# A change to a kernel

A Trainium2 kernel in raw Bass. Each change is traced through the code before it is run; then its result is given, and at the end why.

## The inputs

The reference program's inputs, by name, type and shape:

~~~text
x: float32 [2, 1024, 256]
ctx_1024: float32 [2, 77, 256]
mask_Bx1xS2_if1: int32 [2, 1, 77]
L0_attn_w_attn: float32 [256, 768]
L0_attn_b_attn: float32 [768]
L0_attn_w_proj: float32 [256, 256]
L0_attn_b_proj: float32 [256]
L0_xattn_Wq: float32 [256, 256]
L0_xattn_bq: float32 [256]
L0_xattn_Wk: float32 [256, 256]
L0_xattn_bk: float32 [256]
L0_xattn_Wv: float32 [256, 256]
L0_xattn_bv: float32 [256]
L0_xattn_Wo: float32 [256, 256]
L0_xattn_bo: float32 [256]
L0_ffn_centroids: float32 [8, 256]
L0_ffn_ln_g: float32 [8, 256]
L0_ffn_ln_b: float32 [8, 256]
L0_ffn_w1: float32 [8, 1024, 256]
L0_ffn_b1: float32 [8, 1024]
L0_ffn_w2: float32 [8, 256, 1024]
L0_ffn_b2: float32 [8, 256]
L1_attn_W_qkv: float32 [256, 3072]
L1_attn_b_qkv: float32 [3072]
L1_attn_W_out: float32 [1024, 256]
L1_attn_b_out: float32 [256]
L1_xattn_w_q: float32 [256, 256]
L1_xattn_b_q: float32 [256]
L1_xattn_w_k: float32 [256, 256]
L1_xattn_b_k: float32 [256]
L1_xattn_w_v: float32 [256, 256]
L1_xattn_b_v: float32 [256]
L1_xattn_w_o: float32 [256, 256]
L1_xattn_b_o: float32 [256]
L1_ffn_ln1_w: float32 [256]
L1_ffn_ln2_w: float32 [256]
L1_ffn_wq: float32 [256, 256]
L1_ffn_wk: float32 [256, 256]
L1_ffn_wv: float32 [256, 256]
L1_ffn_wo: float32 [256, 256]
L1_ffn_gate_w: float32 [8, 256]
L1_ffn_w1: float32 [8, 512, 256]
L1_ffn_w2: float32 [8, 256, 512]
L1_ffn_w3: float32 [8, 512, 256]
~~~

## The kernel

This version passes the check below. Parts that the changes do not touch are left out, as marked.

~~~python
import numpy as np
import concourse.bass as bass
from concourse import mybir
from contextlib import ExitStack
F32 = mybir.dt.float32
BF16 = mybir.dt.bfloat16
I32 = mybir.dt.int32
ALU = mybir.AluOpType
ACT = mybir.ActivationFunctionType
AX = mybir.AxisListType
B, S, D = 2, 1024, 256
T = B * S
P = 128
NT = T // P
KD = D // P
C = 256
NC = T // C
CT = C // P
SC = 77
HEADS = 16
E = 8
R = 256
# ... lines 23 to 59 left out
def wait(eng, sem, value):
    if not isinstance(value, int) or value > 0:
        eng.wait_ge(sem, value)
class Stage:
    def __init__(self, nc, name):
        self.nc, self.name, self.ctx, self.sems = nc, name, ExitStack(), []
    def __enter__(self):
        return self
    def __exit__(self, *_):
        if self.sems:
            self.nc.clear_and_free_semaphores(self.sems)
            self.nc.all_engine_barrier()
        self.ctx.close()
    def sb(self, name, shape, dt=F32):
        return self.ctx.enter_context(self.nc.sbuf_tensor(f"{self.name}_{name}", shape, dt))
    def ps(self, name, shape, dt=F32):
        return self.ctx.enter_context(self.nc.psum_tensor(f"{self.name}_{name}", shape, dt))
    def sem(self, name):
        self.sems.append(self.nc.alloc_semaphore(name=f"{self.name}_{name}"))
        return self.sems[-1]
    def block(self):
        return self.nc.Block()
def setup_stage(nc, G, x):
    with Stage(nc, "init") as st:
        filled, shaped, done = st.sem("filled"), st.sem("shaped"), st.sem("done")
        mS = st.sb("maskS", [P, P])
        mT = st.sb("maskT", [P, P])
        with st.block() as block:
            @block.sync
            def _(sp):
                sp.dma_start(G["X"][:], x.rearrange("(t p) d -> p t d", p=P)).then_inc(G["x_loaded"], 16)
# ... lines 91 to 108 left out
            def _(dve):
                dve.wait_ge(shaped, 5)
                dve.tensor_copy(G["identb"][:], G["ident"][:])
                dve.tensor_copy(G["maskS"][:], mS[:])
                dve.tensor_copy(G["maskT"][:], mT[:]).then_inc(done, 1)
def token_stage(nc, G, tag, *, norm, attn=None, resid=None, units=(), rope=False, wide=None,
# ... lines 115 to 123 left out
    NU = n_units + n_rot + n_rows_units
    SETS = [list(range(s, min(s + 4, n_units))) for s in range(0, n_units, 4)]
    NS = len(SETS)
    USET = len(SETS[0]) if SETS else 0
    RP = 4 if NU >= 4 else 2
# ... lines 129 to 176 left out
        loads, first_loads = [], []
# ... lines 178 to 272 left out
            def _(pool):
                if outs is None and not NS or wide is not None:
                    return
                def step(front, middle, back):
                    if back:
                        store_sets(pool, back)
                    if middle:
                        store_values(pool, middle)
                in_stages(pool, NC, step)
                all_stored(pool)
# ... lines 283 to 517 left out
def context_stage(nc, G, tag, ctxT, layers, mask, mask_out):
    W = B * SC
    NL = len(layers)
# ... lines 521 to 525 left out
        parts = [st.sb(f"parts{l}", [P, KD, 3, W], BF16) for l in range(NL)]
# ... lines 527 to 531 left out
        loaded, ready, stored, done = st.sem("loaded"), st.sem("ready"), st.sem("stored"), st.sem("done")
# ... lines 533 to 562 left out
            def _(pe):
                pe.wait_ge(loaded, n_loads)
                for l in range(NL):
                    for m in range(KD):
                        for k in range(KD):
                            pe.matmul(psK[l][m][:, 0:W], wks[l][:, k, m * P:(m + 1) * P], cT[:, k, :],
                                      start=(k == 0), stop=(k == KD - 1))
                    for b in range(B):
                        for k in range(KD):
                            mm = pe.matmul(psV[l][b][0:SC, 0:D], cT[:, k, b * SC:(b + 1) * SC], wvs[l][:, k, :],
                                           start=(k == 0), stop=(k == KD - 1))
                    mm.then_inc(ready, 1)
# ... lines 575 to 605 left out
Q_PARTS = (0, 0, 1, 1, 0, 2)
K_PARTS = (0, 1, 0, 1, 2, 0)
def spread(costs_front, costs_back, first):
    work, total = np.cumsum(costs_back[first:]), sum(costs_front)
    done = np.cumsum(costs_front)
    return [0] * first + [int(np.searchsorted(done, w / work[-1] * total * (1 + 1e-9), side="right")) for w in work]
def attention_stage(nc, G, tag, *, q, k, v, o, causal=False, cross=False, mask=None, sums=None):
    H, hd = 4, 16
    n_groups = (HEADS // H) * B
    KT = [(0, SC)] if cross else [(i * P, P) for i in range(S // P)]
    NK = SC if cross else S
    QT = S // P
    scale = float(hd) ** -0.5
# ... lines 619 to 622 left out
    NS = len(units1)
    ugs = [(qh, i, max(0, k0 - 512 * qh) if causal else 0) for qh in range(2) for i, (k0, _) in enumerate(KT)
           if not causal or k0 < 512 * (qh + 1)]
    NUG, NST = len(ugs), len(ugs) * H
    HALF = [ug[0] for ug in ugs].index(1) * H
    RING = 3
    VC = H * (hd + 1)
    VT = 1 if cross else QT
    n_turns = 1 if cross else 2
    TR = H * QT // n_turns
    if not cross:
        due = spread([(t + 1) * P if causal else S for t, _ in units1],
                     [512 - ugs[u // H][2] for u in range(NST)], 5)
        INVERT_AT = NS // 2 if causal else NS // 4
    with Stage(nc, tag) as st:
        qs = [st.sb(f"qs{p}", [P, 2, H, 512], BF16) for p in range(3)]
        ks = [st.sb(f"ks{p}", [P, H, SC] if cross else [P, 2, H, 512], BF16) for p in range(3)]
        vs = [st.sb(f"vs{p}", [P, VT, H, hd + 1]) for p in range(3)]
        pr = [st.sb(f"probs{r}", [P, H, 512]) for r in range(RING)]
        osb = [st.sb(f"osb{p}", [P, S]) for p in range(3)]
# ... lines 643 to 647 left out
            rec = st.sb("rec", [P, S])
        on = [st.sb(f"on{p}", [P, S]) for p in range(3)]
        if sums is not None:
            sm, inv = st.sb("sums", [P, H * S // P]), st.sb("inverses", [P, H * S // P])
        mx = st.sb("mx", [P, 2, H, QT // 2])
        neg = st.sb("neg", [TR, P])
        nres = st.sb("nres", [TR, P])
        nparts = [[st.sb(f"nparts{p}{w}", [TR, 3, P], BF16) for w in range(n_turns)] for p in range(3)]
        ps1 = [st.ps(f"rows{p}", [P, S]) for p in range(2)]
        ps2 = [st.ps(f"cols{p}", [P, 512]) for p in range(2)]
        psO = st.ps("out", [P, S])
        ld = [st.sem(f"loaded{p}") for p in range(3)]
        mld = [[st.sem(f"max_placed{p}{w}") for w in range(n_turns)] for p in range(3)]
        if sums is not None:
            sums_out, sums_in = st.sem("sums_out"), st.sem("sums_in")
            inv_out, inv_in = st.sem("inverses_out"), st.sem("inverses_in")
        ones_set = [st.sem("first_ones_set"), st.sem("other_ones_set")]
        out_zeroed = st.sem("out_zeroed")
        s_ready, s_free = st.sem("rows_ready"), st.sem("rows_free")
        mt_ready, mt_done, neg_ready = st.sem("max_turned"), st.sem("max_read"), st.sem("neg_ready")
        st_ready, ex_done, pv_done = st.sem("cols_ready"), st.sem("exp_done"), st.sem("pv_done")
        o_copied = st.sem("out_copied")
        o_turned, q_done, o_back = st.sem("out_turned"), st.sem("out_q_done"), st.sem("out_turned_back")
        n_st = 1 if cross else H
        rec_done, o_done = st.sem("sums_inverted"), st.sem("out_done")
        stored = [st.sem(f"stored{p}") for p in range(3)]
        n_ld = 2 * len(Q_PARTS) + (mask is not None) + 1
        with st.block() as block:
# ... lines 676 to 697 left out
                def exchange(g, p):
                    sp.wait_ge(o_copied, g + 1)
                    sp.dma_start(sums[0, p].rearrange("(h t) -> h t", h=H), osb[p][hd:P:32, :]).then_inc(sums_out, 16)
                    sp.wait_ge(sums_out, 16 * (g + 1))
                    sp.dma_start(sm[:], sums[0, p].rearrange("(p x) -> p x", p=P)).then_inc(sums_in, 16)
                    sp.wait_ge(rec_done, g + 1)
                    sp.dma_start(sums[1, p].rearrange("(p x) -> p x", p=P), inv[:]).then_inc(inv_out, 16)
                    sp.wait_ge(inv_out, 16 * (g + 1))
                    wait(sp, o_done, g)
                    for h in range(H):
                        sp.dma_start(rec[32 * h:32 * h + hd, :], sums[1, p, h * S:(h + 1) * S].partition_broadcast(hd)
                                     ).then_inc(inv_in, 16)
                def place(piece, w):
                    g, p, r = piece
                    sp.wait_ge(neg_ready, n_turns * g + w + 1)
                    for i in range(3):
                        dst = qs[p][K1 + i:K1 + i + 1]
                        dst = dst if n_turns == 1 else dst[:, w:w + 1]
                        sp.dma_start(dst.rearrange("p a h (t q) -> p (a h t) q", q=P),
                                     nparts[p][w][:, i, :]).then_inc(mld[p][w], 16)
# ... lines 718 to 810 left out
                def turn_max(front, w):
                    g = front[0]
                    pe.wait_ge(s_free, g * NS + (w + 1) * NS // n_turns)
                    part = (mx[:] if n_turns == 1 else mx[:, w:w + 1]).rearrange("p a h t -> p (a h t)")
                    pe.transpose(ps1[1 - cross][0:TR, 0:P], part, G["ident"][:]).then_inc(mt_ready, 1)
# ... lines 816 to 906 left out
            def _(act):
# ... lines 908 to 911 left out
                def step(front, back):
# ... lines 913 to 915 left out
                    for u in range(NST):
                        ug, h = u // H, u % H
                        qh, i, c0 = ugs[ug]
                        rows = KT[i][1]
# ... lines 920 to 922 left out
                        act.activation(pr[ug % RING][0:rows, h, c0:512], ps2[u % 2][0:rows, 0:512 - c0], ACT.Exp,
                                       scale=scale).then_inc(ex_done, 1)
                    act.wait_ge(pv_done, (g + 1) * NUG)
# ... lines 926 to 928 left out
                    else:
                        wait(act, o_done, g - 1)
                    act.activation(osb[p][:], psO[:], ACT.Copy).then_inc(o_copied, 1)
# ... lines 932 to 935 left out
            def _(dve):
# ... lines 937 to 940 left out
                dve.memset(G["tick"][:], 0.0).then_inc(ones_set[0], 1)
                dve.memset(psO[:], 0.0).then_inc(out_zeroed, 1)
                def invert_sums(g):
                    dve.wait_ge(sums_in, 16 * (g + 1))
                    wait(dve, inv_out, 16 * g)
                    dve.reciprocal(inv[:], sm[:]).then_inc(rec_done, 1)
                def divide(g):
# ... lines 948 to 952 left out
                    for a in range(2):
                        tiles = slice(QT // 2 * a, QT // 2 * (a + 1))
                        ins = dve.tensor_tensor(on_q[:, :, a], turned[:, tiles, :, 0:hd],
                                                inv_q[:, tiles].broadcast_to([P, QT // 2, H, hd]), ALU.mult)
                    ins.then_inc(q_done, 1)
                def negate_max(front, w):
                    g, p, r = front
                    wait(dve, mld[p][w], 16 * 3 * r)
                    dve.wait_ge(mt_ready, n_turns * g + w + 1)
                    dve.tensor_scalar(neg[:], ps1[1 - cross][0:TR, 0:P], -1.0, None, ALU.mult).then_inc(mt_done, 1)
                    dve.drain()
                    parts = nparts[p][w]
# ... lines 965 to 970 left out
                    dve.tensor_tensor(parts[:, 2, :], nres[:], parts[:, 1, :], ALU.subtract).then_inc(neg_ready, 1)
                def maxima(front, invert=None):
                    g, p, r = front
                    for s, (t, h) in enumerate(units1):
                        if invert is not None and s == INVERT_AT:
                            invert_sums(invert)
                        dve.wait_ge(s_ready, g * NS + s + 1)
                        if cross:
                            view = ps1[(s + cross) % 2][:].rearrange("p (a n) -> p a n", a=2)[:, :, 0:4 * SC]
                            dve.tensor_reduce(mx[:, :, h, :], view.rearrange("p a (b n) -> p a b n", b=4), AX.X,
                                              ALU.max).then_inc(s_free, 1)
                        else:
                            n = (t + 1) * P if causal else S
                            at = mx[:, t // 4, h, t % 4:t % 4 + 1]
                            dve.tensor_reduce(at, ps1[(s + cross) % 2][:, 0:n], AX.X, ALU.max).then_inc(s_free, 1)
                        if n_turns == 2 and s == NS // 2:
                            negate_max(front, 0)
                    negate_max(front, n_turns - 1)
                def step(front, back):
                    g = back[0] if back else 0
                    later = not isinstance(g, int) or g > 0
                    if front and cross:
                        maxima(front)
                        if later:
                            divide(g - 1)
                    elif front:
                        maxima(front, g - 1 if later else None)
                    elif cross:
                        divide(g - 1)
                        divide(g)
                    else:
# ... lines 1002 to 1007 stand in the diff
    QT = S // P
    HQ = QT // 2
    scale = float(hd) ** -0.5
    ROWS = 2 * HQ
    RING = QT
    NADD = 6
    added_at = (1, 1, 2, 3, 4, 4, 5, 6)
    with Stage(nc, tag) as st:
        qs = [st.sb(f"qs{p}", [P, S], BF16) for p in range(2)]
        ks = [st.sb(f"ks{p}", [P, S], BF16) for p in range(2)]
        qf = [st.sb(f"qf{p}", [P, S]) for p in range(2)]
        kf = [st.sb(f"kf{p}", [P, S]) for p in range(2)]
        nmx = [st.sb(f"nmx{p}", [P, S], BF16) for p in range(2)]
        vs = [st.sb(f"vs{p}", [P, QT, 2 * (hd + 1)]) for p in range(2)]
        onesb = st.sb("onesb", [P, P], BF16)
        pr = [st.sb(f"probs{r}", [P, 2, 512]) for r in range(RING)]
        part = [[st.sb(f"sums{w}{j}", [P, 2, 512]) for j in range(2)] for w in range(2)]
        lsb = st.sb("lsb", [P, 512])
        sm, inv = st.sb("sm", [P, 2, 8]), st.sb("inv", [P, 8])
        total = st.sb("total", [P, 8])
        rec = st.sb("rec", [P, 512])
        osb = [st.sb(f"osb{w}", [P, 512]) for w in range(2)]
        on = [st.sb(f"on{w}", [P, 512]) for w in range(2)]
        mxw, mx = st.sb("mxw", [P, 2, 2, HQ]), st.sb("mx", [P, 2, HQ])
        neg, nres = st.sb("neg", [ROWS, P]), st.sb("nres", [ROWS, P])
        nparts = [st.sb(f"nparts{w}", [ROWS, 3, P], BF16) for w in range(2)]
        psR = st.ps("rows", [P, 2, 512])
        psC = [st.ps(f"cols{i}", [P, 2, 512]) for i in range(2)]
        psO = [st.ps(f"out{w}", [P, 512]) for w in range(2)]
        ld = [st.sem(f"loaded{p}") for p in range(2)]
        vld = [st.sem(f"values_loaded{p}") for p in range(2)]
        mld = [[st.sem(f"max_placed{p}{w}") for w in range(2)] for p in range(2)]
        set_up, cast = st.sem("constants_set"), st.sem("cast")
        s_ready, s_free = st.sem("rows_ready"), st.sem("rows_free")
        mx_ready, mt_ready, mt_done = st.sem("max_ready"), st.sem("max_turned"), st.sem("max_read")
        neg_ready = st.sem("neg_ready")
        st_ready, ex_done, pv_done = st.sem("cols_ready"), st.sem("exp_done"), st.sem("pv_done")
        added, l_ready, l_copied = st.sem("exp_added"), st.sem("sums_ready"), st.sem("sums_copied")
        sums_out, sums_in = st.sem("sums_out"), st.sem("sums_in")
        inv_done, inv_out, rec_in = st.sem("sums_inverted"), st.sem("inverses_out"), st.sem("inverses_in")
        o_copied, o_done = st.sem("out_copied"), st.sem("out_done")
        stored = [st.sem(f"stored{w}") for w in range(2)]
        with st.block() as block:
            @block.sync
            def _(sp):
                def load_qk(front):
                    g, p, r = front
                    feats, cols = bass.ds(r * P, P), slice(p * S, (p + 1) * S)
                    wait(sp, st_ready, (g - 1) * 2 * QT)
                    sp.dma_start(kf[p][:], k[feats, cols]).then_inc(ld[p], 16)
                    sp.dma_start(qf[p][:], q[feats, cols]).then_inc(ld[p], 16)
                def load_v(front):
                    g, p, r = front
                    wait(sp, pv_done, (g - 1) * 2 * QT)
# ... lines 1062 to 1064 left out
                def place(piece, w):
                    g, p, r = piece
                    sp.wait_ge(neg_ready, 2 * g + w + 1)
                    for h in range(2):
                        for i in range(3):
                            sp.dma_start(nmx[p][64 * h + i:64 * h + i + 1, 512 * w:512 * (w + 1)].rearrange(
                                "p (t q) -> p t q", q=P), nparts[w][HQ * h:HQ * (h + 1), i, :]).then_inc(mld[p][w], 16)
                def sums_to_rows(u, w):
                    sp.wait_ge(l_copied, u + 1)
                    sp.dma_start(sums[0, w], lsb[0:P:32, :]).then_inc(sums_out, 16)
                def sums_from_rows(u, w):
                    sp.wait_ge(sums_out, 16 * (u + 1))
                    sp.dma_start(sm[:], sums[0, w].rearrange("(j h) (a x) -> (h a) j x", j=2, x=8)
                                 ).then_inc(sums_in, 16)
                def spread_inverses(u, w):
                    sp.wait_ge(inv_done, u + 1)
                    sp.dma_start(sums[1, w, 0:2].rearrange("h (a x) -> (h a) x", x=8), inv[:]).then_inc(inv_out, 16)
                    sp.wait_ge(inv_out, 16 * (u + 1))
                    wait(sp, o_done, u)
# ... lines 1084 to 1149 left out
                def rows_step(piece, w, j):
                    g, p, r = piece
                    n = (2 * g + w) * ROWS + j
                    t, a = 512 * w + P * (j // 2), 512 * (j % 2)
                    if w == 0 and j == 0:
                        pe.wait_ge(cast, g + 1)
                    wait(pe, s_free, n)
                    for h in range(2):
                        rows = slice(64 * h, 64 * (h + 1))
                        mm = pe.matmul(psR[:, h, :], qs[p][rows, t:t + P], ks[p][rows, a:a + 512], start=True, stop=True)
                    mm.then_inc(s_ready, 1)
                def turn_max(piece, w):
                    u = 2 * piece[0] + w
                    pe.wait_ge(mx_ready, u + 1)
                    pe.transpose(psR[0:ROWS, 0, 0:P], mx[:].rearrange("p h t -> p (h t)"), G["ident"][:]
                                 ).then_inc(mt_ready, 1)
# ... lines 1166 to 1255 left out
                def copy_out(u, w):
                    act.wait_ge(pv_done, (u + 1) * QT)
                    wait(act, o_done, u - 1)
                    act.activation(osb[w][:], psO[w][:], ACT.Copy).then_inc(o_copied, 1)
# ... lines 1260 to 1296 left out
                def maximum(piece, w, j):
                    g, p, r = piece
                    dve.wait_ge(s_ready, (2 * g + w) * ROWS + j + 1)
                    dve.tensor_reduce(mxw[:, j % 2, :, j // 2:j // 2 + 1], psR[:], AX.X, ALU.max).then_inc(s_free, 1)
                def join_maxima(piece, w):
                    dve.drain()
                    wait(dve, mt_ready, 2 * piece[0] + w)
                    dve.tensor_tensor(mx[:], mxw[:, 0], mxw[:, 1], ALU.max).then_inc(mx_ready, 1)
# ... lines 1305 to 1368 left out
def route_stage(nc, G, tag, K, rows, sorted_rows, table, place, weight):
    NJ = n_pieces(K)
    KN = K * NT
# ... lines 1372 to 1377 left out
        first = st.sb("first", [P, NT])
# ... lines 1379 to 1382 left out
        pos = st.sb("pos", [P, KN, E])
        posr = st.sb("posr", [P, KN])
        ex, owner = st.sb("ex", [P, NT]), st.sb("owner", [P, NJ])
        ge = st.sb("ge", [P, NJ])
        zero = st.sb("zero", [P, 2, D])
        psB, psT_ = st.ps("before", [P, KN * E]), st.ps("totals", [P, KN * E])
# ... lines 1389 to 1393 left out
            def _(pool):
                pool.iota(iota_i[:], pattern=[[0, NT], [1, E]], base=0, channel_multiplier=0)
                pool.iota(start_i[:], pattern=[[R, NJ]], base=0, channel_multiplier=0).then_inc(iotas, 1)
                pool.wait_ge(placed, 1)
                pool.wait_ge(cleared, NJ * 16)
                for k in range(K):
                    for t in range(NT):
                        pool.indirect_dma_start(
                            sorted_rows, bass.IndirectOffsetOnAxis(ap=place[:, k * NT + t:k * NT + t + 1], axis=0),
                            rows[:, t, :], None).then_inc(sent, 16)
                pool.wait_ge(sent, K * NT * 16)
            @block.sync
            def _(sp):
                sp.wait_ge(zeroed, 1)
                for j in range(NJ):
                    sp.dma_start(sorted_rows[j * R:(j + 1) * R, :].rearrange("(t p) d -> p t d", p=P), zero[:]
                                 ).then_inc(cleared, 16)
                sp.wait_ge(cleared, NJ * 16)
            @block.tensor
            def _(pe):
                pe.wait_ge(oh_ready, 1)
                flat = oh[:].rearrange("p s e -> p (s e)")
                pe.matmul(psB[:], G["lower"][:], flat, start=True, stop=True)
                pe.matmul(psT_[:], G["ones"][:], flat, start=True, stop=True).then_inc(counted, 1)
            @block.scalar
            def _(act):
                act.wait_ge(exp_in, 1)
                act.activation(ex[:], first[:], ACT.Exp).then_inc(exp_out, 1)
# ... lines 1422 to 1481 left out
def expert_stage(nc, G, tag, K, sorted_rows, results, table, *, F, w1, w2, w3=None, b1=None, b2=None, g=None, b=None):
    NJ = n_pieces(K)
    NF = F // P
    RT = R // P
    UP = NF * (2 if w3 is not None else 1)
    affine = g is not None
    with Stage(nc, tag) as st:
# ... lines 1489 to 1503 left out
        ld = [st.sem(f"loaded{p}") for p in range(2)]
# ... lines 1505 to 1507 left out
        stored = [st.sem(f"stored{p}") for p in range(2)]
        x_ld = [st.sem(f"rows_loaded{p}") for p in range(2)]
        n_x_ld = 16 * (3 if affine else 1)
        n_ld = 16 * (3 + RT if affine else 3)
        with st.block() as block:
# ... lines 1513 to 1581 left out
            def _(act):
                def step(front, back):
# ... lines 1584 to 1590 left out
                    if front:
# ... lines 1592 to 1594 left out
                        for k in range(KD):
                            dst = xT[p][:, k, :].rearrange("p (t q) -> p t q", q=P)
                            if affine:
                                ins = act.activation(dst, psX[p][:, :, k, :], ACT.Identity, scale=gb[p][:, 0, k:k + 1],
                                                     bias=gb[p][:, 1, k:k + 1])
                            else:
                                ins = act.activation(dst, psX[p][:, :, k, :], ACT.Copy)
# ... lines 1602 to 1604 left out
            def _(dve):
                def step(front, back):
# ... lines 1607 to 1614 left out
                    else:
                        for m in range(NF):
                            dve.wait_ge(gated, j * NF + m + 1)
                            dve.wait_ge(u_ready, j * UP + 2 * m + 2)
                            dve.tensor_tensor(h[p][:, m, :], psU[(2 * m + 1) % 4][:, 0:R], gate[:, m % 2, :],
                                              ALU.mult).then_inc(u_free, 2)
                    dve.wait_ge(d_ready, j + 1)
                    wait(dve, stored[p], 16 * r)
# ... lines 1623 to 1627 left out
def combine_stage(nc, G, tag, K, results, place, weight, add, out=None):
    with Stage(nc, tag) as st:
        got = st.sb("got", [P, K * NT, D])
        fetched, ready, stored = st.sem("fetched"), st.sem("ready"), st.sem("stored")
        X = G["X"]
        with st.block() as block:
            @block.gpsimd
            def _(pool):
                for t in range(NT):
                    for k in range(K):
                        pool.indirect_dma_start(
                            got[:, t * K + k, :], None, results,
                            bass.IndirectOffsetOnAxis(ap=place[:, k * NT + t:k * NT + t + 1], axis=0)
                        ).then_inc(fetched, 16)
            @block.vector
            def _(dve):
                dve.tensor_tensor(X[:], X[:], add[:], ALU.add)
                dve.drain()
                dve.wait_ge(fetched, 16 * K * NT)
                for k in range(K):
                    for t in range(NT):
                        ins = dve.scalar_tensor_tensor(X[:, t, :], got[:, t * K + k, :], weight[:, k, t:t + 1],
                                                       X[:, t, :], ALU.mult, ALU.add)
                        if k == K - 1:
                            ins.then_inc(ready, 1)
                    dve.drain()
            @block.sync
            def _(sp):
                if out is not None:
                    for t in range(NT):
                        sp.wait_ge(ready, t + 1)
                        sp.dma_start(out[t * P:(t + 1) * P, :], X[:, t, :]).then_inc(stored, 16)
                    sp.wait_ge(stored, 16 * NT)
def decoder(nc, A, out):
    G = {"cos": A["cos"], "sin": A["sin"]}
    Q16 = nc.dram_tensor("q16_scratch", (3, HEADS // 4, 2 * B, 64, 512), BF16, kind="Internal").ap()
    K16 = nc.dram_tensor("k16_scratch", (3, HEADS // 4, 2 * B, 64, 512), BF16, kind="Internal").ap()
    V16 = nc.dram_tensor("v16_scratch", (HEADS // 4, 2 * B, P, 4, 4 * 17), F32, kind="Internal").ap()
# ... lines 1666 to 1670 left out
    OA = nc.dram_tensor("attn_scratch", (HEADS // 4, 2 * B, 64, 512), F32, kind="Internal").ap()
    SU = nc.dram_tensor("sums_scratch", (2, 3, 4 * S), F32, kind="Internal").ap()
    SW = nc.dram_tensor("sums_wide_scratch", (2, 2, 4, 512), F32, kind="Internal").ap()
    OW = nc.dram_tensor("attn_wide_scratch", (1024, T), F32, kind="Internal").ap()
    SR = nc.dram_tensor("sorted_scratch", (n_pieces(2) * R, D), F32, kind="Internal").ap()
    RE = nc.dram_tensor("results_scratch", (n_pieces(2) * R, D), F32, kind="Internal").ap()
    def units(*scratches):
        return [[scr[:, 2 * m + e] for e in range(2)] for scr in scratches for m in range(2)]
    a16 = dict(q=Q16, k=K16, v=V16, o=OA, sums=SU)
    with Stage(nc, "g") as g:
        for name in ("X", "Y", "Z"):
            G[name] = g.sb(name, [P, NT, D])
        G["ident"], G["lower"], G["ones"], G["sel16"] = (g.sb(n, [P, P]) for n in ("ident", "lower", "ones", "sel16"))
        G["x_loaded"] = g.sem("x_loaded")
        G["identb"], G["maskS"], G["maskT"] = (g.sb(n, [P, P], BF16) for n in ("identb", "maskSb", "maskTb"))
        G["eps"], G["tick"] = g.sb("eps", [P, 1]), g.sb("tick", [1, 1])
        G["logits"] = g.sb("logits", [P, NT, E])
        place = [g.sb(f"place{k}", [P, k * NT], I32) for k in (1, 2)]
        weight = [g.sb(f"weight{k}", [P, k, NT]) for k in (1, 2)]
        table = [g.sb(f"table{k}", [1, n_pieces(k)], I32) for k in (1, 2)]
        setup_stage(nc, G, A["x"])
        context_stage(nc, G, "c", A["ctxT"], [(A["wk1"], A["bk1"], A["wv1"], A["bv1"], CK[0], CV[0]),
# ... lines 1693 to 1699 stand in the diff
        token_stage(nc, G, "t2", norm="ln_ln", attn=(OA, A["wo1"], A["bo1"]), resid=G["X"], gate=A["cent"])
        route_stage(nc, G, "r2", 1, G["Z"], SR[0:n_pieces(1) * R, :], table[0], place[0], weight[0])
        expert_stage(nc, G, "e2", 1, SR, RE, table[0], F=1024, w1=A["w1_2"], w2=A["w2_2"], b1=A["b1_2"], b2=A["b2_2"],
                     g=A["g_2"], b=A["b_2"])
        combine_stage(nc, G, "m2", 1, RE[0:n_pieces(1) * R, :], place[0], weight[0], G["Y"])
        token_stage(nc, G, "t3", norm="ln", resid=G["X"], units=[{}] * 16, wide=QKW, wf=A["wf3"],
                    bf=A["bf3"], wv=A["wv3"], bv=A["bv3"], outs=VW, heads_group=2, hd=64)
        wide_attention_stage(nc, G, "a3", q=QKW[0:1024], k=QKW[1024:2048], v=VW, o=OW, sums=SW)
        token_stage(nc, G, "t4", norm="ln", attn=(OW, A["wo3"], A["bo3"]), resid=G["X"], units=units(Q16),
                    wf=A["wq4"], bf=A["bq4"])
# ... lines 1710 to 1716 stand in the diff
        combine_stage(nc, G, "m6", 2, RE, place[1], weight[1], G["Y"], out)
def layout(inputs):
    a = {k: np.asarray(v) for k, v in inputs.items()}
    c = np.ascontiguousarray
    per_part = lambda v: c(v.reshape(-1, P).T)
    swap = np.arange(D) ^ 1
    w, bias = a["L0_attn_w_attn"], a["L0_attn_b_attn"]
    wq, wk, bq, bk = w[:, :D], w[:, D:2 * D], bias[:D], bias[D:2 * D]
    hd = D // HEADS
    inv = (np.float32(1.0) / np.float32(10000.0) ** (np.arange(0, hd, 2, dtype=np.float32) / np.float32(hd))
           ).astype(np.float32)
    freqs = np.repeat(np.arange(S, dtype=np.float32)[:, None] * inv[None, :], 2, axis=-1)
    sign = np.where(np.arange(hd) % 2 == 0, -1.0, 1.0).astype(np.float32)
    table = lambda t: c(np.tile(t.T.astype(np.float32), (P // hd, B)))
    out = {
        "x": c(a["x"].reshape(T, D)),
        "ctxT": c(a["ctx_1024"].reshape(B * SC, D).T),
        "mask": c(a["mask_Bx1xS2_if1"]),
        "cos": table(np.cos(freqs)), "sin": table(np.sin(freqs) * sign),
# ... lines 1736 to 1774 left out
~~~

## The check

Each version is built for the chip and then run in the instruction-level simulator with its race detector on. The run must end, and the outputs must be finite and agree with the reference within bounds. A version can fail by a data race, a semaphore race, a deadlock, NaN or inf, wrong values, a read of memory that it has not written, or a refusal by the build. The simulator fills memory that was never written with NaN and refuses most reads of bytes that still belong to an earlier tile.

## Change 1, to the kernel above

~~~diff
--- before.py
+++ after.py
@@ -1002,6 +1002,367 @@
                         invert_sums(g - 1)
                         invert_sums(g)
                 in_thirds(dve, n_groups, step)
+MAIN_PARTS = ((0, 0), (0, 1), (1, 0))
+REST_PARTS = ((2, 0), (0, 2), (1, 1))
+def narrow_attention_stage(nc, G, tag, *, q, k, v, o, sums, causal=False):
+    H, hd = 4, 16
+    NG = (HEADS // H) * B
+    QT = S // P
+    scale = float(hd) ** -0.5
+    MAX_ROW = 16 * len(MAIN_PARTS)
+    MAIN = [slice(64 * e, 64 * e + MAX_ROW) for e in range(2)]
+    MAIN_MAX = [slice(64 * e, 64 * e + MAX_ROW + 2) for e in range(2)]
+    RING = 4
+    LAG = 3
+    VC = hd + 1
+    TR = H * QT // 2
+    ugs = [(w, i, max(0, i * P - 512 * w) if causal else 0) for w in range(2) for i in range(QT)
+           if not causal or i * P < 512 * (w + 1)]
+    NUG = len(ugs)
+    periods = [(ug, hp) for ug in range(NUG) for hp in range(2)]
+    NPER = len(periods)
+    UNIT0 = [ugs[ug][0] for ug, _ in periods].index(1)
+    unit_end = [max(ug for ug in range(NUG) if ugs[ug][0] == w) + 1 for w in range(2)]
+    steps = [[(t, hp, a, min(512, n - 512 * a))
+              for t in range(4 * w, 4 * w + 4) for n in [(t + 1) * P if causal else S]
+              for hp in range(2) for a in range(2) if 512 * a < n] for w in range(2)]
+    NS = len(steps[0]) + len(steps[1])
+    def stream(g):
+        out = []
+        for w in range(2):
+            todo = [("step", g, w, j) for j in range(len(steps[w]))]
+            u = 2 * g + w - 1
+            out += todo[:2] + [("turn", u // 2, u % 2, 0)] + todo[2:]
+        return out
+    NPOS = NS + 2
+    assert NPOS % 2 == 0
+    def cost(slot):
+        return 0.7 if slot[0] == "turn" else 0.1 + steps[slot[2]][slot[3]][3] * 2 / 960
+    period_cost = [0.1 + 2 * (512 - ugs[ug][2]) / 960 for ug, _ in periods]
+    whole = sum(cost(s) for s in stream(1))
+    START1 = sum(period_cost[:UNIT0]) / sum(period_cost)
+    LEAD = 6.0 / whole
+    front_cost = np.cumsum([cost(s) for s in stream(1)])
+    turn_at = max(0.0, START1 - LEAD) * whole
+    CUT = NPOS
+    while CUT > len(steps[0]) + 4 and front_cost[-1] - front_cost[CUT - 2] + front_cost[2] <= turn_at:
+        CUT -= 1
+    def body(g):
+        first = stream(g)[len(steps[0]) + 4:] if g == 0 else stream(g)[CUT:]
+        return first + (stream(g + 1)[:CUT] if g + 1 < NG else [("turn", g, 1, 0)])
+    def prologue():
+        return [s for s in stream(0)[:len(steps[0]) + 4] if s[1] >= 0]
+    def plan(g):
+        slots = body(g)
+        turn = slots.index(("turn", g, 1, 0)) + 1
+        if g == 0:
+            parts = [(slots[:turn], period_cost[:UNIT0 - 1]), (slots[turn:], period_cost[UNIT0 - 1:])]
+        elif g + 1 < NG:
+            parts = [(slots, period_cost)]
+        else:
+            regular = plan(1)
+            return [min(len(slots), d) if d < body(1).index(("turn", 1, 1, 0)) + 1 else len(slots) for d in regular]
+        due, done = [], 0
+        for some, costs in parts:
+            work, time = np.cumsum([cost(s) for s in some]), np.cumsum(costs)
+            due += [done + int(np.searchsorted(work, tm / time[-1] * work[-1] * (1 + 1e-9), side="right"))
+                    for tm in time]
+            done += len(some)
+        return due
+    with Stage(nc, tag) as st:
+        qs = [st.sb(f"qs{p}", [P, 2, 2, H // 2, 512], BF16) for p in range(3)]
+        ks = [st.sb(f"ks{p}", [P, 2, 2, H // 2, 512], BF16) for p in range(3)]
+        vs = [st.sb(f"vs{p}", [P, QT, H, VC]) for p in range(3)]
+        pr = [st.sb(f"probs{r}", [P, H, 512]) for r in range(RING)]
+        osb = [st.sb(f"osb{p}", [P, S]) for p in range(3)]
+        rec = st.sb("rec", [P, S])
+        on = [st.sb(f"on{p}", [P, S]) for p in range(3)]
+        sm, inv = st.sb("sums", [P, H * S // P]), st.sb("inverses", [P, H * S // P])
+        mxw = [st.sb(f"mxw{w}", [P, 2, 2, H // 2, QT // 2]) for w in range(2)]
+        mx = st.sb("mx", [P, TR])
+        nparts = [st.sb(f"nparts{w}", [TR, 2, P], BF16) for w in range(2)]
+        psR = [st.ps(f"rows{b}", [P, 2, 512]) for b in range(2)]
+        psC = [st.ps(f"cols{e}", [P, 512]) for e in range(2)]
+        psO = [st.ps(f"out{w}", [P, 512]) for w in range(2)]
+        ld = [st.sem(f"loaded{p}") for p in range(3)]
+        mld = [[st.sem(f"max_placed{p}{w}") for w in range(2)] for p in range(3)]
+        ones_set = [st.sem("first_ones_set"), st.sem("other_ones_set")]
+        out_zeroed = st.sem("out_zeroed")
+        s_ready, s_free = st.sem("rows_ready"), st.sem("rows_free")
+        mx_ready, mt_ready, mt_done = st.sem("max_ready"), st.sem("max_turned"), st.sem("max_read")
+        st_ready, ex_done, pv_done = st.sem("cols_ready"), st.sem("exp_done"), st.sem("pv_done")
+        o_copied, rec_done, o_done = st.sem("out_copied"), st.sem("sums_inverted"), st.sem("out_done")
+        sums_out, sums_in = st.sem("sums_out"), st.sem("sums_in")
+        inv_out, inv_in = st.sem("inverses_out"), st.sem("inverses_in")
+        stored = [st.sem(f"stored{p}") for p in range(3)]
+        def loads(p, g):
+            for s in range(len(MAIN_PARTS)):
+                for e in range(2):
+                    rows = slice(64 * e + 16 * s, 64 * e + 16 * s + 16)
+                    for kind, parts in enumerate((MAIN_PARTS, REST_PARTS)):
+                        for x, t, part in ((q, qs, parts[s][0]), (k, ks, parts[s][1])):
+                            src = x.rearrange("i g o f t -> i (g o) f t")[part, 2 * g:2 * g + 2]
+                            yield (t[p][rows, kind].rearrange("r a m t -> r (a m) t"),
+                                   src.rearrange("a (m e r) t -> e r (a m) t", e=2, r=16)[e])
+            yield (vs[p][:].rearrange("p (a t) h x -> p a (t h x)", a=2),
+                   v.rearrange("g o p t x -> (g o) p (t x)")[2 * g:2 * g + 2].rearrange("a p x -> p a x"))
+        n_ld = len(list(loads(0, 0)))
+        with st.block() as block:
+            @block.sync
+            def _(sp):
+                def load(g):
+                    p = g % 3
+                    wait(sp, pv_done, (g - 2) * NUG)
+                    for n, (dst, src) in enumerate(loads(p, g)):
+                        if n == (n_ld - 1) // 3 * 2 and g < 3:
+                            sp.wait_ge(ones_set[min(p, 1)], 1)
+                        sp.dma_start(dst, src).then_inc(ld[p], 16)
+                def place(g, w):
+                    p = g % 3
+                    sp.wait_ge(mt_done, 2 * g + w + 1)
+                    for e in range(2):
+                        for i in range(2):
+                            row = 64 * e + MAX_ROW + i
+                            sp.dma_start(qs[p][row:row + 1, 0, w].rearrange("p m (t q) -> p (m t) q", q=P),
+                                         nparts[w][TR // 2 * e:TR // 2 * (e + 1), i, :]).then_inc(mld[p][w], 16)
+                def exchange(g):
+                    p = g % 3
+                    sp.wait_ge(o_copied, 2 * (g + 1))
+                    sp.dma_start(sums[0, p % 2].rearrange("(h t) -> h t", h=H), osb[p][hd:P:32, :]).then_inc(sums_out, 16)
+                    sp.wait_ge(sums_out, 16 * (g + 1))
+                    sp.dma_start(sm[:], sums[0, p % 2].rearrange("(p x) -> p x", p=P)).then_inc(sums_in, 16)
+                    sp.wait_ge(rec_done, g + 1)
+                    sp.dma_start(sums[1, p % 2].rearrange("(p x) -> p x", p=P), inv[:]).then_inc(inv_out, 16)
+                    sp.wait_ge(inv_out, 16 * (g + 1))
+                    wait(sp, o_done, g)
+                    for h in range(H):
+                        sp.dma_start(rec[32 * h:32 * h + hd, :],
+                                     sums[1, p % 2, h * S:(h + 1) * S].partition_broadcast(hd)).then_inc(inv_in, 16)
+                load(0)
+                place(0, 0)
+                for g in range(NG):
+                    if g + 1 < NG:
+                        load(g + 1)
+                    if causal:
+                        place(g, 1)
+                    if g:
+                        exchange(g - 1)
+                    if not causal:
+                        place(g, 1)
+                    if g + 1 < NG:
+                        place(g + 1, 0)
+                exchange(NG - 1)
+            @block.gpsimd
+            def _(pool):
+                for p in (1, 2):
+                    for e in range(2):
+                        pool.memset(ks[p][64 * e + 32:64 * e + 64, 0], 1.0)
+                    pool.drain()
+                pool.memset(rec[:], 0.0)
+                pool.drain()
+                pool.sem_inc(ones_set[1], 1)
+                for g in range(NG):
+                    p = g % 3
+                    pool.wait_ge(inv_in, 16 * H * (g + 1))
+                    wait(pool, stored[p], g // 3 * H * 16)
+                    pool.tensor_tensor(on[p][:], osb[p][:], rec[:], ALU.mult).then_inc(o_done, 1)
+                    pool.wait_ge(o_done, g + 1)
+                    for h in range(H):
+                        pool.dma_start(o.rearrange("g o f t -> (g o) f t")[2 * g:2 * g + 2, 16 * h:16 * h + 16]
+                                       .rearrange("a f t -> f a t"),
+                                       on[p][32 * h:32 * h + 16, :].rearrange("f (a t) -> f a t", a=2)
+                                       ).then_inc(stored[p], 16)
+                for p in range(3):
+                    pool.wait_ge(stored[p], (NG - p + 2) // 3 * H * 16)
+            @block.tensor
+            def _(pe):
+                def buffer_free(g, pos):
+                    if g == 0 and pos < 2:
+                        return
+                    kind, gp, w, j = (stream(g)[pos - 2] if pos >= 2 else stream(g - 1)[NPOS - 2 + pos])
+                    if gp < 0:
+                        kind, gp, w, j = stream(0)[pos - 4]
+                    if kind == "turn":
+                        pe.wait_ge(mt_done, 2 * gp + w + 1)
+                    else:
+                        pe.wait_ge(s_free, gp * NS + w * len(steps[0]) + j + 1)
+                def rows_step(g, w, j, dst):
+                    t, hp, a, n = steps[w][j]
+                    p = g % 3
+                    diag = causal and 512 * a + n == (t + 1) * P
+                    for e in range(2):
+                        mm = pe.matmul(dst[:, e, 0:n], qs[p][MAIN[e], 0, t // 4, hp, t % 4 * P:(t % 4 + 1) * P],
+                                       ks[p][MAIN[e], 0, a, hp, 0:n], start=True, stop=not diag)
+                    if not diag:
+                        mm.then_inc(s_ready, 1)
+                    return [(dst, n)] if diag else []
+                def mask_rows(dst, n):
+                    for e in range(2):
+                        mm = pe.matmul(dst[:, e, n - P:n], G["identb"][:], G["maskS"][:], start=False, stop=True)
+                    mm.then_inc(s_ready, 1)
+                def turn_max(g, w, dst):
+                    pe.wait_ge(mx_ready, 2 * g + w + 1)
+                    pe.transpose(dst[0:TR, 0, 0:P], mx[:], G["ident"][:]).then_inc(mt_ready, 1)
+                def run(slot):
+                    kind, g, w, j = slot
+                    if kind == "turn" and (g, w) == (NG - 1, 1):
+                        pe.wait_ge(s_free, NG * NS)
+                        turn_max(g, w, psR[0])
+                        return []
+                    owner = g if kind == "step" or w == 0 else g + 1
+                    pos = stream(owner).index(slot)
+                    if pos == 0:
+                        pe.wait_ge(ld[owner % 3], 16 * n_ld * (owner // 3 + 1))
+                    buffer_free(owner, pos)
+                    if kind == "step":
+                        return rows_step(g, w, j, psR[pos % 2])
+                    turn_max(g, w, psR[pos % 2])
+                    return []
+                def cols_pair(g, n):
+                    ug, hp = periods[n]
+                    w, i, c0 = ugs[ug]
+                    p, at = g % 3, g * NPER + n
+                    if n in (0, UNIT0):
+                        pe.wait_ge(mld[p][w], 16 * 4 * (g // 3 + 1))
+                    diag = causal and i * P >= 512 * w
+                    def score(e, rows, kind, start, stop):
+                        return pe.matmul(psC[e][:, 0:512 - c0], ks[p][rows, kind, i // 4, hp, i % 4 * P:(i % 4 + 1) * P],
+                                         qs[p][rows, kind, w, hp, c0:512], start=start, stop=stop)
+                    for e in range(2):
+                        wait(pe, ex_done, 2 * at - 1 + e)
+                        score(e, MAIN_MAX[e], 0, True, False)
+                    for e in range(2):
+                        mm = score(e, MAIN[e], 1, False, not diag)
+                        if not diag:
+                            mm.then_inc(st_ready, 1)
+                    return diag
+                def mask_cols():
+                    for e in range(2):
+                        pe.matmul(psC[e][:, 0:P], G["identb"][:], G["maskT"][:], start=False, stop=True
+                                  ).then_inc(st_ready, 1)
+                def values(g, n):
+                    ug, part = periods[n]
+                    w, i, c0 = ugs[ug]
+                    p = g % 3
+                    if part == 0:
+                        pe.wait_ge(ex_done, (g * NUG + ug + 1) * H)
+                        if i == 0:
+                            wait(pe, o_copied, 2 * g + w - 1)
+                    if part == 1 and i == 0:
+                        return
+                    mid = (c0 + 512) // 2
+                    a, b = (0, 512) if i == 0 else (c0, mid) if part == 0 else (mid, 512)
+                    last = ug + 1 == unit_end[w]
+                    for h in range(H):
+                        mm = pe.matmul(psO[w][32 * h:32 * h + VC, a:b], vs[p][:, i, h, :], pr[ug % RING][:, h, a:b],
+                                       start=i == 0, stop=last and part == 1)
+                    if part == 1 or i == 0:
+                        mm.then_inc(pv_done, 1)
+                for slot in prologue():
+                    for dst, n in run(slot):
+                        mask_rows(dst, n)
+                pe.wait_ge(ones_set[0], 1)
+                pe.wait_ge(ones_set[1], 1)
+                pe.wait_ge(out_zeroed, 1)
+                for g in range(NG):
+                    slots, due, s = body(g), plan(g), 0
+                    for n in range(NPER):
+                        unmasked = []
+                        for slot in slots[s:due[n]]:
+                            for dst, cols in unmasked:
+                                mask_rows(dst, cols)
+                            unmasked = run(slot)
+                        s = max(s, due[n])
+                        diag = cols_pair(g, n)
+                        for dst, cols in unmasked:
+                            mask_rows(dst, cols)
+                        if diag:
+                            mask_cols()
+                        if n >= LAG:
+                            values(g, n - LAG)
+                        elif g:
+                            values(g - 1, NPER + n - LAG)
+                    assert s == len(slots)
+                for n in range(NPER - LAG, NPER):
+                    values(NG - 1, n)
+            @block.scalar
+            def _(act):
+                def copy_out(g, w):
+                    act.wait_ge(pv_done, g * NUG + unit_end[w])
+                    if w == 0:
+                        wait(act, o_done, g - 2)
+                    act.activation(osb[g % 3][:, 512 * w:512 * (w + 1)], psO[w][:], ACT.Copy).then_inc(o_copied, 1)
+                for g in range(NG):
+                    for n, (ug, hp) in enumerate(periods):
+                        w, i, c0 = ugs[ug]
+                        at = g * NPER + n
+                        for e in range(2):
+                            act.wait_ge(st_ready, 2 * at + e + 1)
+                            if hp == 0 and e == 0:
+                                wait(act, pv_done, g * NUG + ug - RING + 1)
+                            act.activation(pr[ug % RING][:, 2 * hp + e, c0:512], psC[e][:, 0:512 - c0], ACT.Exp,
+                                           scale=scale).then_inc(ex_done, 1)
+                        if n == LAG and g:
+                            copy_out(g - 1, 1)
+                        if n == UNIT0 + LAG:
+                            copy_out(g, 0)
+                copy_out(NG - 1, 1)
+            @block.vector
+            def _(dve):
+                for e in range(2):
+                    ins = dve.memset(ks[0][64 * e + 32:64 * e + 64, 0], 1.0)
+                ins.then_inc(ones_set[0], 1)
+                for w in range(2):
+                    ins = dve.memset(psO[w][:], 0.0)
+                ins.then_inc(out_zeroed, 1)
+                def maximum(g, w, j, src):
+                    t, hp, a, n = steps[w][j]
+                    dve.wait_ge(s_ready, g * NS + w * len(steps[0]) + j + 1)
+                    dve.tensor_reduce(mxw[w][:, a, :, hp, t % 4:t % 4 + 1], src[:, :, 0:n], AX.X, ALU.max
+                                      ).then_inc(s_free, 1)
+                def join_maxima(g, w):
+                    dve.drain()
+                    wait(dve, mt_ready, 2 * g + w)
+                    halves = [mxw[w][:, a].rearrange("p e m t -> p (e m t)") for a in range(2)]
+                    if causal and w == 0:
+                        dve.tensor_copy(mx[:], halves[0]).then_inc(mx_ready, 1)
+                    else:
+                        dve.tensor_tensor(mx[:], halves[0], halves[1], ALU.max).then_inc(mx_ready, 1)
+                def negate_max(g, w, src):
+                    dve.wait_ge(mt_ready, 2 * g + w + 1)
+                    if g:
+                        dve.wait_ge(mld[(g - 1) % 3][w], 16 * 4 * ((g - 1) // 3 + 1))
+                    dve.tensor_scalar(nparts[w][:, 0, :], src[0:TR, 0, 0:P], -1.0, None, ALU.mult)
+                    dve.drain()
+                    dve.scalar_tensor_tensor(nparts[w][:, 1, :], src[0:TR, 0, 0:P], -1.0, nparts[w][:, 0, :],
+                                             ALU.mult, ALU.subtract).then_inc(mt_done, 1)
+                def invert_sums(g):
+                    dve.wait_ge(sums_in, 16 * (g + 1))
+                    wait(dve, inv_out, 16 * g)
+                    dve.reciprocal(inv[:], sm[:]).then_inc(rec_done, 1)
+                def run(slot):
+                    kind, g, w, j = slot
+                    if kind == "turn":
+                        owner = g if w == 0 else g + 1
+                        pos = stream(owner).index(slot)
+                        negate_max(g, w, psR[pos % 2])
+                        return
+                    pos = stream(g).index(slot)
+                    maximum(g, w, j, psR[pos % 2])
+                    if j == len(steps[w]) - 1:
+                        join_maxima(g, w)
+                for slot in prologue():
+                    run(slot)
+                for g in range(NG):
+                    slots, due = body(g), plan(g)
+                    at = due[(UNIT0 + LAG + 4) if causal else (UNIT0 // 2 + 2)]
+                    for s, slot in enumerate(slots):
+                        if g and s == at:
+                            invert_sums(g - 1)
+                        run(slot)
+                    if g and at >= len(slots):
+                        invert_sums(g - 1)
+                invert_sums(NG - 1)
 def wide_attention_stage(nc, G, tag, *, q, k, v, o, sums):
     hd = 64
     n_groups = HEADS // 2 * B
@@ -1693,7 +2054,7 @@
                                               (A["wk4"], A["bk4"], A["wv4"], A["bv4"], CK[1], CV[1])], A["mask"], CM)
         token_stage(nc, G, "t0", x_loaded=G["x_loaded"], norm="ln", resid=G["X"], units=units(Q16, K16), rope=True, wf=A["wf0"], bf=A["bf0"],
                     wv=A["wv0"], bv=A["bv0"], outs=V16)
-        attention_stage(nc, G, "a0", causal=True, **a16)
+        narrow_attention_stage(nc, G, "a0", causal=True, **a16)
         token_stage(nc, G, "t1", norm="ln", attn=(OA, A["wo0"], A["bo0"]), resid=G["X"], units=units(Q16),
                     wf=A["wq1"], bf=A["bq1"])
         attention_stage(nc, G, "a1", q=Q16, k=CK[0], v=CV[0], o=OA, cross=True, mask=CM)
@@ -1710,7 +2071,7 @@
         attention_stage(nc, G, "a4", q=Q16, k=CK[1], v=CV[1], o=OA, cross=True)
         token_stage(nc, G, "t5", norm="ln_rms", attn=(OA, A["wo4"], A["bo4"]), resid=G["X"], units=units(Q16, K16),
                     wf=A["wf5"], fscale=A["ln1"], wv=A["wv5"], outs=V16)
-        attention_stage(nc, G, "a5", **a16)
+        narrow_attention_stage(nc, G, "a5", **a16)
         token_stage(nc, G, "t6", norm="rms", attn=(OA, A["wo5"], None), resid=G["Y"], ln2=A["ln2"], gate=A["gate"])
         route_stage(nc, G, "r6", 2, G["Z"], SR, table[1], place[1], weight[1])
         expert_stage(nc, G, "e6", 2, SR, RE, table[1], F=512, w1=A["w1_6"], w3=A["w3_6"], w2=A["w2_6"])
~~~

### Trace

1. Hunks in order.
- Hunk 1 adds `MAIN_PARTS`, `REST_PARTS` and `narrow_attention_stage`. It brings q/k tiles by kind, `pr` with RING 4, `mxw`, `mx` and `nparts`. PSUM is `psR` (2 x 2 banks), `psC` (2) and `psO` (2). It brings its own semaphores, a slot planner, and DRAM scratch `sums[.., p % 2]`.
- Hunk 2 makes a0 call it with causal=True, and hunk 3 makes a5 call it without.

2. Space. PSUM is 4+2+2 = 8 banks, exactly full. SBUF per partition: qs and ks 49152, vs 6528, pr 32768, osb 12288, rec 4096, on 12288, small tiles about 2 KiB. That is near 119 KB, and the globals add about 52 KB. This is far under 208 KiB.

3. Loads and ones rows. There are 3·2·2·2 = 24 q/k loads plus one for v, so `n_ld` is 25. `(n_ld - 1) // 3 * 2` is 16, the first load of s=2, which writes rows 32..47 under the memset of 32..63. That load waits `ones_set[min(p, 1)]`, so the memset comes first. Rows 48 and 49 stay 1.0 in ks and receive the maximum parts in qs. Source `(m e r)` makes head 2m+e, matching `pr[...][:, 2 * hp + e]`. Reuse of p waits `pv_done` at (g-2)·NUG, which covers all of group g-3.

4. Planner, causal. steps are 8 and 16, NS 24, NPOS 26, NUG 12, NPER 24, UNIT0 8. Stream cost is 23.0 and period cost 21.6. `turn_at` is about 0.53 while `front_cost[2]` is 1.43, so CUT stays 26. body(1) is stream(2), with turn (1,1) at index 2. due[1] is 4, so the turn is issued before period 8 waits `mld[p][1]`. The first group forces it by period 6. The last group has one slot, issued at n=0.

5. Planner, full. NS is 32, NPOS 34, UNIT0 16, and CUT falls to 26. In groups 1 to 6 turn (g,1) has index 10 and is issued at n=10, before 16. Turn (g+1,0) is at position 19, inside the cut. The last body has 9 slots, and the min rule reaches 9. No deadlock appears here.

6. psR reuse. At pos 4 of group 0 the previous slot is the skipped turn, and `stream(0)[pos - 4]` yields pos 0. At pos 0 of group 1 the wait is on position NPOS-2 of the previous stream, of equal parity. The last turn uses psR[0] on PE, and DVE finds it at position 2, so also psR[0]. PE waited `s_free` NG·NS. Masks are issued before the next `run`, so no reader waits on an unissued mask.

7. psC: period `at` waits `ex_done` 2at-1+e, precisely the earlier exp on that bank. psO[w] waits `o_copied` 2g+w-1, the copy of g-1. pr: ACT waits `pv_done` at ug-3, and NUG is 12 or 16, divisible by 4. The e=0 and e=1 row tiles target different banks. Rows 17..31 of each psO quadrant are zeroed by the memset, awaited through `out_zeroed`.

8. Maxima. `join_maxima` drains, then waits `mt_ready` 2g+w before rewriting mx. mxw is split by w. In the causal first half only a=0 is read, which is all that was written. nparts[w] reuse waits the preceding group's four DMAs. Two bf16 parts shift the exponent by a tiny amount that cancels in the division by sums.

9. osb[g % 3] is rewritten by copy_out(g,0) after `o_done` g-2, which is group g-3 finished. rec is rewritten after `wait(sp, o_done, g)`. DVE's invert slot is due[15] (causal) or due[10], while the copy it depends on is at n=3, so that chain is live.

10. DRAM scratch: which slots follow each other? p = g % 3 and `p % 2` give, for g=0..7, slots 0,1,0,0,1,0,0,1. Groups 2 and 3 share slot 0, as do 5 and 6. For `sums[0, ...]`, the read of g=2 raised `sums_in`, DVE awaited it, and SP awaited `rec_done`; that half is ordered.

11. For `sums[1, 0]`: exchange(2) ends with four broadcasts `sums[1, p % 2, h * S:(h + 1) * S].partition_broadcast(hd)`, each incrementing `inv_in`. SP never waits `inv_in`. exchange(3) then issues the write `sp.dma_start(sums[1, p % 2]..., inv[:])`. Does a wait in between cover the reads? Only Pool awaits `inv_in` 192 (16·4·3), then raises `o_done` to 3. exchange(3)'s `wait(sp, o_done, g)` asks for 3, but stands after this write.

12. Other chains to that write: exchange(2) asked `o_done` 2. load(5) waits `pv_done` 3·NUG. place(4,1) waits `mt_done` 10. exchange(3) waits `o_copied` 8, `sums_out` 64 and `rec_done` 4. copy_out(3,0) asks only `o_done` 1. DVE's inversion asks `sums_in` 64 and `inv_out` 48. None implies `o_done` 3 or `inv_in` 192.

13. Could the shared SP queue order them? The Trainium skill, on DMA bandwidth and descriptors, says nothing orders DMAs across the 16 engines and that the completion semaphore is the author's ordering. Within one engine's queue an earlier read does finish before a later descriptor completes, but the broadcasts and the write from `inv` have different shapes and split over engines differently. So the read of group 2's inverses and the write of group 3's inverses are unordered on the same DRAM bytes. Groups 5 and 6 repeat it. With alternating slots, the `o_done` wait in the previous exchange would have covered the reader; the 0,0 pair escapes that.

14. Weighing. Everything else closes. The fault is a missing order between DRAM accesses in a0, first met at group 3. Actual timing leaves many microseconds, so values would probably be right, but a detector that goes by ordering should report it. The remaining uncertainty is whether it treats DMAs of one queue as ordered. A data race is forecast.

Verdict before the run: it fails with a data race (chance of passing: 30 in 100).

### Result

The version passed the check. It also gave the right result on a Trainium2 chip.

## Why change 1 passed

A near version failed with a semaphore race:

~~~text
SemaphoreRace: PE (I-1686) waits for semaphore $104 a0_max_placed00 >= 32, which can be met by SP (I-1188) (incremented it to 16), SP (I-1189) (incremented it to 32) and also by SP (I-1190) (incremented it to 48), SP (I-1191) (incremented it to 64): on hardware the wait may pass after either.
~~~

From that version to this one:

~~~diff
--- before.py
+++ after.py
@@ -1224,5 +1224,5 @@
                     p, at = g % 3, g * NPER + n
                     if n in (0, UNIT0):
-                        pe.wait_ge(mld[p][w], 16 * 2 * (g // 3 + 1))
+                        pe.wait_ge(mld[p][w], 16 * 4 * (g // 3 + 1))
                     diag = causal and i * P >= 512 * w
                     def score(e, rows, kind, start, stop):
@@ -1332,5 +1332,5 @@
                     dve.wait_ge(mt_ready, 2 * g + w + 1)
                     if g:
-                        dve.wait_ge(mld[(g - 1) % 3][w], 16 * 2 * ((g - 1) // 3 + 1))
+                        dve.wait_ge(mld[(g - 1) % 3][w], 16 * 4 * ((g - 1) // 3 + 1))
                     dve.tensor_scalar(nparts[w][:, 0, :], src[0:TR, 0, 0:P], -1.0, None, ALU.mult)
                     dve.drain()
~~~

The count that could most easily break is in `place`. Its loops over `e` and `i` issue 2 × 2 = 4 DMAs on `mld[p][w]`, so one placement adds 64. `cols_pair` waits `16 * 4 * (g // 3 + 1)` before `score` reads the maximum rows through `MAIN_MAX[e]`. `negate_max` waits the same full count before it rewrites `nparts[w]`.

The near version used `16 * 2` in both waits. Its message shows PE waiting for 32 on `a0_max_placed00`, while I-1188 to I-1191 raise it to 16, 32, 48 and 64. Completions of the later DMAs can fill a count of 32. The rule is in the message and in the Trainium skill's page on DMA bandwidth and descriptors.

The DRAM scratch reuse also holds. Before `exchange(3)` overwrites `sums[1, 0]`, SP waits `rec_done` 4. DVE raises that only after `sums_in` 64, from a [128, 32] load. That shape gives k = 16. In each engine's ring the load's writes come after every earlier read, including those of group 2's broadcasts into `rec`, so their reads are over.

The trace in hindsight. Steps 12 and 13 went wrong. Step 12 listed `rec_done` 4 and `sums_in` 64, then said "None implies `o_done` 3 or `inv_in` 192" and asked nothing more of them. Finished reads are enough here, without either semaphore value. Step 13 compared only the broadcasts with the write from `inv`, and skipped the DMA between them: `sp.dma_start(sm[:], ...)`, whose 128 partitions use all 16 engines and whose full count DVE awaits.

The order of a later write after an earlier read in each engine's ring, with `dve.wait_ge(sums_in, 16 * (g + 1))` and `sp.wait_ge(rec_done, g + 1)`, closes the suspicion. By that rule the passing version does not have the race. How the checker models this is not shown by any message, so its acceptance by this route is only likely.

Step 8 mentioned four DMAs for `nparts`, but step 4 quoted PE's wait on `mld[p][1]` without matching its value to `place`.

To carry over. When a placement is split into more DMAs on one semaphore, recount every wait on it, for the reader and for the reuse of the source. Before calling a DRAM write after an earlier read on one issuing queue unordered, look for a DMA between the two accesses that uses every engine the read used and whose full count is awaited.
